# A change to a kernel

A Trainium2 kernel in raw Bass. Each change is traced through the code before it is run; then its result is given, and at the end why.

## The inputs

From the reference program:

~~~python
kernel_name = 'mk_macaron_d1_jaxref_r8_9aa959'
~~~

The reference program's inputs, by name, type and shape:

~~~text
L0_attn_x: float32 [8, 512, 128]
L0_attn_w_q: float32 [128, 128]
L0_attn_w_k: float32 [128, 32]
L0_attn_w_v: float32 [128, 32]
L0_attn_w_o: float32 [128, 128]
L0_ffn_ln1_w: float32 [128]
L0_ffn_ln1_b: float32 [128]
L0_ffn_w_qkv: float32 [128, 384]
L0_ffn_w_proj: float32 [128, 128]
L0_ffn_ln2_w: float32 [128]
L0_ffn_ln2_b: float32 [128]
L0_ffn_gate_w: float32 [128, 8]
L0_ffn_gate_b: float32 [8]
L0_ffn_w1: float32 [8, 128, 512]
L0_ffn_w2: float32 [8, 512, 128]
~~~

## The kernel

This version passes the check below. Parts that the changes do not touch are left out, as marked.

~~~python
from collections import namedtuple
from contextlib import ExitStack
import numpy as np
import concourse.bass as bass
from concourse import mybir
F32 = mybir.dt.float32
F32R = mybir.dt.float32r
U32 = mybir.dt.uint32
ALU = mybir.AluOpType
ACT = mybir.ActivationFunctionType
AX = mybir.AxisListType
P = 128
B, S, D = 8, 512, 128
H, HD = 16, 8
QT = S // P
NT = B * QT
G, J = 4, 4
NG = B * G
KV = 4
E, HID = 8, 512
HT = HID // P
V1 = HD + 1
NBLK = NT + E
# ... lines 24 to 39 stand in the diff
    pass
def sems(ctx, nc, tag, names):
    handles, fields, values = [], [], []
    for entry in names.split():
        name, _, n = entry.partition(":")
        new = [nc.alloc_semaphore(name=f"{tag}_{name}{i}") for i in range(int(n or 1))]
# ... lines 46 to 53 left out
def layer_norm(dve, c, s, value, src, dst, var_ready, std_ready, count):
    nc = c.nc
    dve.sem_inc(s.held, 1)
    for t in range(QT):
        ins = nc.vector.bn_stats(c.stats[:, t, :], src(t))
    ins.then_inc(s.ln, 1)
    dve.wait_ge(s.ln, value + 1)
    dve.sem_inc(s.held, 1)
    for t in range(QT):
        ins = nc.vector.bn_aggr(c.moments[:, t, :], c.stats[:, t, :])
    ins.then_inc(s.ln, 1)
    dve.wait_ge(s.ln, value + 2)
    nc.vector.tensor_scalar(c.vareps[:, :], c.moments[:, :, 1], EPS, None, ALU.add).then_inc(var_ready, 1)
# ... lines 67 to 69 left out
    for t in range(QT):
        ins = nc.vector.tensor_scalar(dst(t), src(t), c.moments[:, t, 0:1], c.rstd[:, t:t + 1],
                                      ALU.subtract, ALU.mult)
    ins.then_inc(s.ln, 1)
# ... lines 74 to 76 left out
    c.nc.scalar.activation(c.std[:, :], c.vareps[:, :], ACT.Sqrt).then_inc(std_ready, 1)
def setup(nc, c, a):
    with ExitStack() as ctx:
        s = sems(ctx, nc, "set", "weights x zeroed swapped spread")
        block = ctx.enter_context(nc.Block())
# ... lines 82 to 96 stand in the diff
                (c.w2[:, :].rearrange("p (g n) -> p g n", g=E * HT), a["w2"].rearrange("e (k p) n -> p (e k) n", p=P)),
            ]
            c.late_loads = len(late) + NBLK // 8
            for b in range(B):
                sp.dma_start(cols(c.X, b * S, S).rearrange("p (t d) -> p t d", t=QT),
                             a["x"][b].rearrange("(t p) d -> p t d", p=P)).then_inc(s.x, 16)
            for dst, src in loads:
                sp.dma_start(dst, src).then_inc(s.weights, 16)
            for dst, src in late:
                sp.dma_start(dst, src).then_inc(c.late, 16)
            sp.wait_ge(s.zeroed, 1)
            for k in range(NBLK // 8):
                sp.dma_start(c.sorted_x[k * 8 * P:(k + 1) * 8 * P, :].rearrange("(p r) d -> p (r d)", p=P),
                             c.N[:, 0:8 * D]).then_inc(c.late, 16)
            sp.wait_ge(s.x, 16 * B)
        @block.gpsimd
        def _(pool):
# ... lines 114 to 117 left out
            nc.gpsimd.affine_select(out=c.ident[:, :], in_=c.ident[:, :], compare_op=ALU.not_equal, fill=1.0,
                                    base=0, pattern=[[-1, P]], channel_multiplier=1)
            nc.gpsimd.affine_select(out=c.upper[:, :], in_=c.upper[:, :], compare_op=ALU.is_gt, fill=0.0,
                                    base=0, pattern=[[1, P]], channel_multiplier=-1)
            nc.gpsimd.iota(c.blocks_i[:, :], pattern=[[1, NBLK]], base=0, channel_multiplier=0)
            nc.gpsimd.iota(c.thresh_i[:, :], pattern=[[P, NT]], base=0, channel_multiplier=0)
            nc.gpsimd.iota(c.down_i[:, :], pattern=[[-1, E]], base=E, channel_multiplier=0).then_inc(s.spread, 1)
        @block.vector
        def _(dve):
# ... lines 127 to 133 stand in the diff
            dve.wait_ge(s.spread, 2)
# ... lines 135 to 147 stand in the diff
            c.N[:, t * D:(t + 1) * D], None,
            c.sorted_y[:, :], bass.IndirectOffsetOnAxis(ap=c.pos[:, t:t + 1], axis=0)).then_inc(gathered, 16)
def combine(dve, c, s, b, gathered, count):
    dve.wait_ge(gathered, count)
    n, y, x = (cols(v, b * S, S) for v in (c.N, c.Y, c.X))
    c.nc.vector.tensor_tensor(n, n, y, ALU.add).then_inc(s.summed, 1)
    dve.wait_ge(s.summed, b + 1)
# ... lines 155 to 165 stand in the diff
        hi = [w[:, 1024:1536], w[:, 1536:2048]]
        lo = [w[:, 2048:2560], w[:, 2560:3072]]
# ... lines 168 to 181 stand in the diff
                for b in range(B):
                    gather_outputs(pool, c, b, s.gathered)
                    pool.wait_ge(s.gathered, 16 * QT * (b + 1))
            if stage == 0:
# ... lines 186 to 192 stand in the diff
                if gather:
                    combine(dve, c, s, b, s.gathered, 16 * QT * (b + 1))
                    dve.wait_ge(s.combined, b + 1)
                if ffn:
                    layer_norm(dve, c, s, b * 8, lambda t: cols(c.X, b * S + t * D, D),
                               lambda t: cols(c.Y, b * S + t * D, D), s.var, s.std, 2 * b)
                    wait(dve, s.transposed, b)
                    layer_norm(dve, c, s, b * 8 + 4, lambda t: cols(c.Y, b * S + t * D, D),
                               lambda t: n_sb[:, t * D:(t + 1) * D], s.var, s.std, 2 * b + 1)
                else:
                    wait(dve, s.transposed, b)
                    layer_norm(dve, c, s, b * 4, lambda t: cols(c.X, b * S + t * D, D),
                               lambda t: n_sb[:, t * D:(t + 1) * D], s.var, s.std, b)
# ... lines 206 to 241 stand in the diff
                    nc.scalar.activation(zT, T[:, :], ACT.Identity, bias=c.ln[:, 1:2],
# ... lines 243 to 277 stand in the diff
                pe.wait_ge(s.ln, b * 4 * norms + 4 * norms)
                wait(pe, s.zT, b)
                for t in range(QT):
                    ins = nc.tensor.transpose(T[:, t * P:(t + 1) * P], n_sb[:, t * D:(t + 1) * D], c.ident[:, :])
                ins.then_inc(s.transposed, 1)
                pe.wait_ge(s.zT, b + 1)
# ... lines 284 to 314 stand in the diff
    BANKS = 3
# ... lines 316 to 408 stand in the diff
            def next_bank():
# ... lines 410 to 437 stand in the diff
                bank = next_bank()
                pe.wait_ge(s.out_copied, n + 1)
                for t in range(QT):
                    ins = nc.tensor.transpose(bank[:, t * P:(t + 1) * P], c.outT[:, t * P:(t + 1) * P], c.ident[:, :])
# ... lines 442 to 577 stand in the diff
        block = ctx.enter_context(nc.Block())
        w = c.work
        a_sb, aT, n_sb, uT = w[:, 0:512], w[:, 512:1024], w[:, 1024:1536], w[:, 1536:2048]
        T, pp, T2, lp = c.bank[0], c.bank[1], c.bank[2], c.bank[3]
        weight = c.wproj if ffn else c.wo
        res = c.Y if ffn else c.X
        def ahead(eng, body):
# ... lines 585 to 589 left out
        def _(pool):
            def stage_in(b):
                wait(pool, s.turned, b)
                nc.gpsimd.tensor_copy(a_sb, cols(c.N, b * S, S)).then_inc(s.staged, 1)
            stage_in(0)
            stage_in(1)
            with pool.Fori(1, B - 1) as b:
                stage_in(b + 1)
        @block.tensor
        def _(pe):
            def project_out(b):
                pe.wait_ge(s.staged, b + 1)
                wait(pe, s.aT, b)
                for t in range(QT):
                    ins = nc.tensor.transpose(T[:, t * P:(t + 1) * P], a_sb[:, t * P:(t + 1) * P], c.ident[:, :])
                ins.then_inc(s.turned, 1)
                pe.wait_ge(s.aT, b + 1)
                wait(pe, s.added, b)
                for t in range(QT):
                    ins = nc.tensor.matmul(pp[:, t * P:(t + 1) * P], aT[:, t * P:(t + 1) * P], weight[:, :],
                                           start=True, stop=True)
                ins.then_inc(s.proj, 1)
            def gate(b):
                pe.wait_ge(s.ln, 4 * b + 4)
                wait(pe, s.uT, b)
                for t in range(QT):
                    ins = nc.tensor.transpose(T2[:, t * P:(t + 1) * P], n_sb[:, t * P:(t + 1) * P], c.ident[:, :])
                ins.then_inc(s.nT, 1)
                pe.wait_ge(s.uT, b + 1)
                wait(pe, s.logged, b)
# ... lines 620 to 622 left out
                ins.then_inc(s.logit, 1)
            def body(b, more):
                if more:
                    project_out(b + 1)
                if ffn:
                    gate(b)
# ... lines 629 to 636 left out
            def body(b, more):
                if more:
                    copy_in(b + 1)
                if ffn:
                    square_root(act, c, s.var, s.std, b)
                    act.wait_ge(s.nT, b + 1)
                    wait(act, s.logit, b)
                    nc.scalar.activation(uT, T2[:, :], ACT.Identity, bias=c.ln[:, 3:4],
                                         scale=c.ln[:, 2:3]).then_inc(s.uT, 1)
                    nc.scalar.activation(cols(c.N, b * S, S), n_sb, ACT.Copy).then_inc(s.kept, 1)
# ... lines 647 to 678 left out
        block = ctx.enter_context(nc.Block())
# ... lines 680 to 686 left out
        nblk, ends, base = small[:, 64:72], small[:, 72:80], small[:, 80:88]
# ... lines 688 to 733 left out
        def _(pe):
            pe.wait_ge(s.onehot, 1)
            nc.tensor.matmul(rank_ps[:, 0:TE], c.upper[:, :], onehot, start=True, stop=True).then_inc(s.counted, 1)
            nc.tensor.matmul(tot_ps[:, 0:TE], c.ones[:, :], onehot, start=True, stop=True).then_inc(s.counted, 1)
        @block.gpsimd
        def _(pool):
            pool.wait_ge(s.positions, 1)
            for t in range(NT):
                nc.gpsimd.indirect_dma_start(
                    c.sorted_x[:, :], bass.IndirectOffsetOnAxis(ap=c.pos[:, t:t + 1], axis=0),
                    c.N[:, t * D:(t + 1) * D], None).then_inc(s.scattered, 16)
            pool.wait_ge(s.scattered, 16 * NT)
def experts(nc, c, stage):
    with ExitStack() as ctx:
        s = sems(ctx, nc, f"e{stage}", "loaded:4 turned uT hidden gelu hidden_turned hT out out_copied stored:4")
        block = ctx.enter_context(nc.Block())
        w = c.work
        ring = 4
        turns = NBLK // ring
# ... lines 753 to 770 left out
        def _(sp):
            def load(i, r, k):
                wait(sp, s.turned, i - ring + 1)
                sp.dma_start(x_sb[r], c.sorted_x[bass.ds(i * P, P), :]).then_inc(s.loaded[r], 16)
            def step(i, r, k):
                if exists(i + 3):
                    load(i + 3, (r + 3) % ring, k)
            for i in range(3):
                load(i, i, 0)
            blocks(sp, step)
        @block.gpsimd
        def _(pool):
            def step(i, r, k):
                pool.wait_ge(s.out_copied, i + 1)
                pool.dma_start(c.sorted_y[bass.ds(i * P, P), :], y_sb[r]).then_inc(s.stored[r], 16)
            blocks(pool, step)
            for r in range(ring):
                pool.wait_ge(s.stored[r], 16 * NBLK // ring)
        @block.tensor
        def _(pe):
            def turn(i, r, k):
                pe.wait_ge(s.loaded[r], 16 * (k + 1))
                wait(pe, s.uT, i - 1)
                nc.tensor.transpose(Tp[r % 2][:, 0:P], x_sb[r], c.ident[:, :]).then_inc(s.turned, 1)
# ... lines 795 to 831 left out
        def _(act):
# ... lines 833 to 837 left out
            def gelu(i, par):
                act.wait_ge(s.hidden, i + 1)
                wait(act, s.hidden_turned, i - 1)
                nc.scalar.activation(h_sb[par], hp[par][:, :], ACT.Gelu_apprx_tanh).then_inc(s.gelu, 1)
            def step(i, r, k):
                if exists(i + 2):
                    affine(i + 2, r % 2)
                if exists(i + 1):
                    gelu(i + 1, (r + 1) % 2)
# ... lines 847 to 851 left out
        def _(dve):
            def step(i, r, k):
                dve.wait_ge(s.hidden_turned, i + 1)
                wait(dve, s.out, i - 1)
                nc.vector.tensor_copy(hT[r % 2], hTp[r % 2][:, :]).then_inc(s.hT, 1)
                dve.wait_ge(s.out, i + 1)
                wait(dve, s.stored[r], 16 * k)
                nc.vector.tensor_copy(y_sb[r], yp[r % 2][:, 0:D]).then_inc(s.out_copied, 1)
            blocks(dve, step)
def finish(nc, c, out):
    with ExitStack() as ctx:
        s = sems(ctx, nc, "fin", "gathered:8 summed combined stored")
        block = ctx.enter_context(nc.Block())
        @block.gpsimd
        def _(pool):
            for b in range(B):
                gather_outputs(pool, c, b, s.gathered[b])
        @block.vector
        def _(dve):
            for b in range(B):
                combine(dve, c, s, b, s.gathered[b], 16 * QT)
        @block.sync
        def _(sp):
            for b in range(B):
                sp.wait_ge(s.combined, b + 1)
                sp.dma_start(out[b].rearrange("(t p) d -> p t d", p=P),
                             cols(c.X, b * S, S).rearrange("p (t d) -> p t d", t=QT)).then_inc(s.stored, 16)
            sp.wait_ge(s.stored, 16 * B)
def build(nc, a, out):
    with ExitStack() as ctx:
        def sb(name, shape, dt=F32):
            return ctx.enter_context(nc.sbuf_tensor(name, shape, dt))
        c = Core()
        c.nc = nc
# ... lines 886 to 900 stand in the diff
        c.maxima = sb("maxima", [P, 32])
        c.maxT = sb("maxT", [16, 4 * P], F32R)
        c.zero_rows = sb("zero_rows", [2, SLOT])
        c.recip = sb("recip", [P, QT * J])
        c.logits, c.reset = sb("logits", [P, NT * E]), sb("reset", [P, E * NT])
# ... lines 906 to 916 stand in the diff
        for stage, ffn in enumerate((True, False, True)):
            project(nc, c, stage, ffn, gather=stage == 1)
            attend(nc, c, stage, ffn)
            finish_attention(nc, c, stage, ffn)
# ... lines 921 to 923 left out
        finish(nc, c, out)
def rope_tables():
    half = HD // 2
    inv = (np.float32(1.0) / np.float32(10000.0) ** (np.arange(half, dtype=np.float32) * np.float32(2.0) / np.float32(HD)))
# ... lines 928 to 944 stand in the diff
        arrays[f"in_{k}"] = v
        args[k] = nc.dram_tensor(f"in_{k}", v.shape, mybir.dt.from_np(v.dtype), kind="ExternalInput").ap()
    out = nc.dram_tensor("out_x", (B, S, D), F32, kind="ExternalOutput").ap()
    build(nc, args, out)
    r = run_bass_kernel_spmd(nc, [arrays], core_ids=[0])
    return r.results[0]["out_x"]
~~~

## The check

Each version is built for the chip and then run in the instruction-level simulator with its race detector on. The run must end, and the outputs must be finite and agree with the reference within bounds. A version can fail by a data race, a semaphore race, a deadlock, NaN or inf, wrong values, a read of memory that it has not written, or a refusal by the build. The simulator fills memory that was never written with NaN and refuses most reads of bytes that still belong to an earlier tile. The race detector takes semaphore waits and drains, with what follows from them, as order. Queue order serves between TensorE's matmuls and transposes, except in the row-tile case below; on another engine it does not order a compute instruction's write after an earlier compute instruction's read, whatever the distance. It also counts as data races, when nothing orders them, two engines on one PSUM bank and 32-partition quadrant, reads included; two matmuls from different row tiles of one tiling mode into one bank and quadrant; and two Pool instructions in which different Q7 cores both read or both write the same 16 partitions, the cores being counted from each operand's start partition. A wait on an engine's compute instruction covers its earlier compute instructions. Most reads of SBUF or PSUM bytes last written under another tensor's name are refused, padding included.

## Change 1, to the kernel above

~~~diff
--- before.py
+++ after.py
@@ -24,16 +24,19 @@
 EPS = 1e-5
 SCALE = float(1.0 / np.sqrt(HD))
 MROW = 32
-SLOT = J * S
+PAIRS = J // 2
+SLOT = PAIRS * S
+TILE = 64
+ROWS = 4 * HD
+VCOLS = G * QT * J * V1
+STORES = 16 * 4
 def wait(eng, sem, value):
     if isinstance(value, int) and value <= 0:
         return
     eng.wait_ge(sem, value)
 def batches(eng, body):
-    body(0)
-    with eng.Fori(1, B - 1) as b:
+    for b in range(B):
         body(b)
-    body(B - 1)
 def cols(tile, start, n):
     return tile[:, bass.ds(start, n)]
 class Core:
@@ -82,15 +85,16 @@
         @block.sync
         def _(sp):
             loads = [
-                (c.wqkv[:, :], a["w_qkv"]),
+                (c.wqk[:, :], a["w_qk"]),
                 (c.ln[:, 0:1], a["ln1_w"].rearrange("(p o) -> p o", o=1)),
                 (c.ln[:, 1:2], a["ln1_b"].rearrange("(p o) -> p o", o=1)),
                 (c.ln[:, 2:3], a["ln2_w"].rearrange("(p o) -> p o", o=1)),
                 (c.ln[:, 3:4], a["ln2_b"].rearrange("(p o) -> p o", o=1)),
-                (c.wq[:, :], a["w_q"]), (c.wk[:, :], a["w_k"]),
             ]
             late = [
-                (c.wproj[:, :], a["w_proj"]), (c.wv[:, :], a["w_v"]), (c.wo[:, :], a["w_o"]),
+                (c.wv_ffn[:, :], a["w_v_ffn"]), (c.wproj[:, :], a["w_proj"]),
+                (c.wqk_mid[:, :], a["w_qk_mid"]), (c.wqk_rot[:, :], a["w_qk_rot"]),
+                (c.wv[:, :], a["w_v"]), (c.wo[:, :], a["w_o"]),
                 (c.gate_w[:, :], a["gate_w"]), (c.cos[:, :], a["cos"]), (c.sin[:, :], a["sin"]),
                 (c.gate_b[:, :], a["gate_b"].rearrange("(o e) -> o e", o=1).broadcast_to((P, E))),
                 (c.w1[:, :].rearrange("p (e n) -> p e n", e=E), a["w1"].rearrange("e p n -> p e n")),
@@ -127,7 +131,7 @@
             nc.vector.memset(c.N[:, 0:8 * D], 0.0).then_inc(s.zeroed, 1)
             nc.vector.memset(c.zero_rows[:, :], 0.0)
             nc.vector.memset(c.reset[:, :], 1.0).then_inc(s.swapped, 1)
-            nc.vector.memset(c.vstage[:, :], 1.0)
+            nc.vector.memset(c.V[:, :], 1.0)
             nc.vector.memset(c.bank[7], 0.0)
             dve.wait_ge(s.swapped, 1)
             nc.vector.memset(c.reset[:, :].rearrange("p (e t) -> p e t", e=E)[:, :, 0:1], 0.0)
@@ -135,13 +139,7 @@
             nc.vector.tensor_copy(c.blocks[:, :], c.blocks_i[:, :])
             nc.vector.tensor_copy(c.thresh[:, :], c.thresh_i[:, :])
             nc.vector.tensor_copy(c.down[:, :], c.down_i[:, :])
-            dve.wait_ge(s.weights, 16 * 7)
-            for w, sw in ((c.wq, c.wq_sw), (c.wk, c.wk_sw)):
-                wv = w[:, :].rearrange("p (h t c) -> p h t c", t=2, c=HD // 2)
-                sv = sw[:, :].rearrange("p (h t c) -> p h t c", t=2, c=HD // 2)
-                for t in range(2):
-                    ins = nc.vector.tensor_copy(sv[:, :, t, :], wv[:, :, 1 - t, :])
-            ins.then_inc(s.swapped, 1)
+            dve.wait_ge(s.weights, 16 * 5)
 def gather_outputs(pool, c, b, gathered):
     for t in range(QT * b, QT * (b + 1)):
         pool.indirect_dma_start(
@@ -155,11 +153,10 @@
     c.nc.vector.scalar_tensor_tensor(out=x, in0=n, scalar=0.5, in1=x, op0=ALU.mult, op1=ALU.add)\
         .then_inc(s.combined, 1)
 def project(nc, c, stage, ffn, gather):
-    rows_k = P if ffn else KV * HD
     norms = 2 if ffn else 1
     with ExitStack() as ctx:
         s = sems(ctx, nc, f"p{stage}", "ln held var std transposed zT qk_ready v_ready "
-                 "hi lo v_staged stored:2 rot v_stored gathered summed combined rings")
+                 "hi lo v_staged stored:2 rot gathered summed combined rings")
         block = ctx.enter_context(nc.Block())
         w = c.work
         n_sb, zT = w[:, 0:512], w[:, 512:1024]
@@ -168,14 +165,13 @@
         rot = [w[:, 3072:3584], w[:, 3584:4096]]
         rot2 = [w[:, 4096:4608], w[:, 4608:5120]]
         T, qkp, vp, swp = c.bank[0], [c.bank[1], c.bank[2]], c.bank[3], [c.bank[4], c.bank[5]]
-        rows = [P, rows_k]
         if ffn:
-            wts = [c.wqkv[:, 0:D], c.wqkv[:, D:2 * D]]
-            wv = c.wqkv[:, 2 * D:3 * D]
+            wts = [c.wqk[:, 0:D], c.wqk[:, D:2 * D]]
+            wv, nv = c.wv_ffn[:, :], D
         else:
-            wts = [c.wq[:, :], c.wk[:, :]]
-            wv = c.wv[:, :]
-        wsw = [c.wq_sw[:, :], c.wk_sw[:, :]]
+            wts = [c.wqk_mid[:, 0:D], c.wqk_mid[:, D:2 * D]]
+            wv, nv = c.wv[:, :], KV * HD
+        wsw = [c.wqk_rot[:, 0:D], c.wqk_rot[:, D:2 * D]]
         @block.gpsimd
         def _(pool):
             if gather:
@@ -186,7 +182,9 @@
                 nc.gpsimd.memset(c.Q[:, :].bitcast(F32), 0.0)
                 nc.gpsimd.memset(c.K[:, :].bitcast(F32), 0.0).then_inc(s.rings, 1)
                 pool.wait_ge(s.rings, 1)
-                nc.gpsimd.memset(c.K[MROW:MROW + 2, :].bitcast(F32), -1.0)
+                for tile in range(2):
+                    r = TILE * tile + ROWS
+                    nc.gpsimd.memset(c.K[r:r + 2, :].bitcast(F32), -1.0)
         @block.vector
         def _(dve):
             def norm(b):
@@ -206,36 +204,29 @@
             def low_parts(b):
                 if not ffn:
                     for i in range(2):
-                        r = rows[i]
                         dve.wait_ge(s.qk_ready, 2 * b + i + 1)
                         wait(dve, s.lo, 2 * b)
-                        nc.vector.tensor_tensor(rot[i][0:r, :], qkp[i][0:r, :], c.cos[0:r, :], ALU.mult)
-                        nc.vector.tensor_tensor(rot2[i][0:r, :], swp[i][0:r, :], c.sin[0:r, :], ALU.mult).then_inc(s.rot, 1)
+                        nc.vector.tensor_tensor(rot[i], qkp[i], c.cos[:, :], ALU.mult)
+                        nc.vector.tensor_tensor(rot2[i], swp[i], c.sin[:, :], ALU.mult).then_inc(s.rot, 1)
                     for i in range(2):
-                        r = rows[i]
                         dve.wait_ge(s.rot, 4 * b + i + 1)
-                        nc.vector.tensor_tensor(rot[i][0:r, :], rot[i][0:r, :], rot2[i][0:r, :], ALU.add).then_inc(s.rot, 1)
+                        nc.vector.tensor_tensor(rot[i], rot[i], rot2[i], ALU.add).then_inc(s.rot, 1)
                 for i in range(2):
-                    r = rows[i]
                     dve.wait_ge(s.hi, 2 * b + i + 1)
-                    wait(dve, s.stored[i], 16 * 2 * b)
+                    wait(dve, s.stored[i], STORES * b)
                     full = qkp[i] if ffn else rot[i]
-                    nc.vector.tensor_tensor(lo[i][0:r, :].bitcast(F32R), full[0:r, :], hi[i][0:r, :],
-                                            ALU.subtract).then_inc(s.lo, 1)
+                    nc.vector.tensor_tensor(lo[i].bitcast(F32R), full, hi[i], ALU.subtract).then_inc(s.lo, 1)
             norm(0)
-            for b in (0,):
-                norm(b + 1)
+            for b in range(B):
+                if b + 1 < B:
+                    norm(b + 1)
                 low_parts(b)
-            with dve.Fori(1, B - 1) as b:
-                norm(b + 1)
-                low_parts(b)
-            low_parts(B - 1)
         @block.scalar
         def _(act):
             def roots(b):
                 for k in range(norms):
                     square_root(act, c, s.var, s.std, norms * b + k)
-            def evacuate(b, last=False):
+            def evacuate(b):
                 act.wait_ge(s.transposed, b + 1)
                 wait(act, s.v_ready, b)
                 if ffn:
@@ -243,35 +234,29 @@
                                          scale=c.ln[:, 0:1]).then_inc(s.zT, 1)
                 else:
                     nc.scalar.activation(zT, T[:, :], ACT.Copy).then_inc(s.zT, 1)
-                if not last:
+                if b + 1 < B:
                     roots(b + 1)
                 for i in range(2):
-                    r = rows[i]
-                    wait(act, s.stored[i], 16 * 2 * b)
+                    wait(act, s.stored[i], STORES * b)
                     if ffn:
                         act.wait_ge(s.qk_ready, 2 * b + i + 1)
                         full = qkp[i]
                     else:
                         act.wait_ge(s.rot, 4 * b + i + 3)
                         full = rot[i]
-                    nc.scalar.activation(hi[i][0:r, :].bitcast(F32R), full[0:r, :], ACT.Copy).then_inc(s.hi, 1)
+                    nc.scalar.activation(hi[i].bitcast(F32R), full, ACT.Copy).then_inc(s.hi, 1)
                 act.wait_ge(s.v_ready, b + 1)
-                wait(act, s.stored[0], 16 * 2 * b)
-                wait(act, s.v_staged, b * QT)
-                wait(act, s.v_stored, 16 * b)
-                vs = c.vstage[:, :].rearrange("p (g k j e) -> p g k j e", g=G, k=QT, j=J)
+                vs = cols(c.V, b * VCOLS, VCOLS).rearrange("p (g k j e) -> p g k j e", g=G, k=QT, j=J)
                 for t in range(QT):
-                    src = vp[:, t * P:t * P + (D if ffn else KV * HD)]
+                    src = vp[:, t * P:t * P + nv]
                     if ffn:
                         src = src.rearrange("p (g j d) -> p g j d", g=G, j=J)
                     else:
                         src = src.rearrange("p (g j d) -> p g j d", g=G, j=1).broadcast_to((P, G, J, HD))
                     nc.scalar.activation(vs[:, :, t, :, 0:HD], src, ACT.Copy).then_inc(s.v_staged, 1)
             roots(0)
-            evacuate(0)
-            with act.Fori(1, B - 1) as b:
+            for b in range(B):
                 evacuate(b)
-            evacuate(B - 1, last=True)
         @block.tensor
         def _(pe):
             def body(b):
@@ -284,31 +269,31 @@
                 wait(pe, s.lo, 2 * b)
                 for i in range(2):
                     if not ffn:
-                        nc.tensor.matmul(swp[i][0:rows[i], :], wsw[i], zT, start=True, stop=True)
-                    nc.tensor.matmul(qkp[i][0:rows[i], :], wts[i], zT, start=True, stop=True).then_inc(s.qk_ready, 1)
+                        nc.tensor.matmul(swp[i], wsw[i], zT, start=True, stop=True)
+                    nc.tensor.matmul(qkp[i], wts[i], zT, start=True, stop=True).then_inc(s.qk_ready, 1)
                 wait(pe, s.v_staged, b * QT)
-                nv = D if ffn else KV * HD
                 for t in range(QT):
                     ins = nc.tensor.matmul(vp[:, t * P:t * P + nv], zT[:, t * P:(t + 1) * P], wv, start=True, stop=True)
                 ins.then_inc(s.v_ready, 1)
             batches(pe, body)
         @block.sync
         def _(sp):
+            def store(scratch, b, first, step, src, done):
+                for part in (first, first + step):
+                    dst = scratch[b * G:(b + 1) * G, :, part * HD:(part + 1) * HD, :]
+                    sp.dma_start(dst.rearrange("g t d (a n) -> (g t) (d a) n", a=PAIRS), src).then_inc(done, 16)
             def body(b):
-                for i in range(2):
-                    sp.wait_ge(s.hi, 2 * b + i + 1)
-                    sp.dma_start(c.qk_scratch[bass.ds(b * 4 + 2 * i, 1), 0:rows[i], :].rearrange("o r n -> (o r) n"),
-                                 hi[i][0:rows[i], :]).then_inc(s.stored[i], 16)
-                    sp.wait_ge(s.lo, 2 * b + i + 1)
-                    sp.dma_start(c.qk_scratch[bass.ds(b * 4 + 2 * i + 1, 1), 0:rows[i], :].rearrange("o r n -> (o r) n"),
-                                 lo[i][0:rows[i], :]).then_inc(s.stored[i], 16)
-                sp.wait_ge(s.v_staged, (b + 1) * QT)
-                sp.dma_start(c.v_scratch[bass.ds(b * G, G), :, :].rearrange("g p n -> p g n"),
-                             c.vstage[:, :].rearrange("p (g n) -> p g n", g=G)).then_inc(s.v_stored, 16)
+                sp.wait_ge(s.hi, 2 * b + 1)
+                store(c.q_scratch, b, 0, 1, hi[0], s.stored[0])
+                sp.wait_ge(s.hi, 2 * b + 2)
+                store(c.k_scratch, b, 0, 2, hi[1], s.stored[1])
+                sp.wait_ge(s.lo, 2 * b + 1)
+                store(c.q_scratch, b, 2, 1, lo[0], s.stored[0])
+                sp.wait_ge(s.lo, 2 * b + 2)
+                store(c.k_scratch, b, 1, 2, lo[1], s.stored[1])
             batches(sp, body)
             for i in range(2):
-                sp.wait_ge(s.stored[i], 32 * B)
-            sp.wait_ge(s.v_stored, 16 * B)
+                sp.wait_ge(s.stored[i], STORES * B)
             if stage == 0:
                 sp.wait_ge(c.late, 16 * c.late_loads)
 class Ring:
@@ -316,93 +301,68 @@
     PROLOGUE = 33
     STEP = 18
     def __init__(self):
-        self.base, self.first, self.n = 0, 0, 0
+        self.n = 0
     @classmethod
     def before(cls, n):
-        if isinstance(n, int) and n == 0:
-            return cls.PROLOGUE
-        return cls.PROLOGUE - 1 + cls.STEP * n
-    def batch(self, b):
-        if not isinstance(b, int) or b:
-            self.base, self.first, self.n = self.before(G * b), (self.PROLOGUE - 1) % self.BANKS, 0
-    def turn(self):
-        n = self.n
-        self.n += 1
-        return self.base + n, (self.first + n) % self.BANKS
+        return cls.PROLOGUE - 1 + cls.STEP * n if n else cls.PROLOGUE
+    def turn(self, n=1):
+        first = self.n
+        self.n += n
+        return first, first % self.BANKS
 def attend(nc, c, stage, ffn):
     with ExitStack() as ctx:
-        s = sems(ctx, nc, f"t{stage}", "filled freed max_hi max_rows:4 loaded:4 v_loaded:4 "
+        s = sems(ctx, nc, f"t{stage}", "filled freed max_hi max_rows:4 loaded:4 "
                  "scores probs pv out_copied recip")
         block = ctx.enter_context(nc.Block())
-        LOADS = 9
+        LOADS = 6
         ring = [c.bank[0], c.bank[1], c.bank[2]]
         scp = [c.pair[0], c.pair[1]]
         outp = c.bank[7]
         prob = c.work[:, :].rearrange("p (r j n) -> p r j n", r=4, j=J)
-        q4 = c.Q[:, :].rearrange("p (s j n) -> p s j n", s=4, j=J)
-        k4 = c.K[:, :].rearrange("p (s j n) -> p s j n", s=4, j=J)
-        v4 = c.V[:, :].rearrange("p (s k j e) -> p s k j e", s=4, k=QT, j=J)
-        def where(b, g, ahead):
-            b2, g2 = b + (g + ahead) // G, (g + ahead) % G
-            if isinstance(b, int) and b2 >= B:
-                return None
-            return b2, g2, G * b2 + g2
+        q4 = c.Q[:, :].rearrange("p (s a n) -> p s a n", s=4, a=PAIRS)
+        k4 = c.K[:, :].rearrange("p (s a n) -> p s a n", s=4, a=PAIRS)
+        v4 = c.V[:, :].rearrange("p (b g k j e) -> p b g k j e", b=B, g=G, k=QT, j=J)
+        def head(t4, slot, j):
+            r = TILE * (j % 2)
+            return t4[r:r + ROWS + 2, slot, j // 2, :]
+        def mcol(n, j, qt):
+            return 16 * (n % 2) + 8 * (j % 2) + 4 * (j // 2) + qt
         @block.sync
         def _(sp):
-            def load(b, g, n):
+            def load(n):
                 wait(sp, s.scores, 8 * (n - 3))
-                done = s.loaded[g]
-                for i, ring in enumerate((q4, k4)):
-                    for part in range(4):
-                        hl = part // 2 if i == 0 else part % 2
-                        src = c.qk_scratch[bass.ds(b * 4 + 2 * i + hl, 1), :, :]
-                        if ffn or i == 0:
-                            src = src[:, g * J * HD:(g + 1) * J * HD, :].rearrange("o (j d) n -> (o d) j n", j=J)
-                        else:
-                            src = src[:, g * HD:(g + 1) * HD, :].rearrange("o (j d) n -> (o d) j n", j=1)\
-                                .broadcast_to((HD, J, S))
-                        sp.dma_start(ring[part * HD:(part + 1) * HD, g, :, :].bitcast(F32), src).then_inc(done, 16)
-                sp.dma_start(c.Q[MROW:MROW + 2, g * SLOT:(g + 1) * SLOT].bitcast(F32), c.zero_rows[:, :]).then_inc(done, 16)
-            def rows_of_max(b, g, n):
-                if isinstance(n, int) and n == 0:
+                g = n % G
+                for t4, scratch in ((q4, c.q_scratch), (k4, c.k_scratch)):
+                    for tile in range(2):
+                        sp.dma_start(t4[TILE * tile:TILE * tile + ROWS, g, :, :].bitcast(F32),
+                                     scratch[n, tile, :, :].rearrange("r (a n) -> r a n", a=PAIRS)).then_inc(s.loaded[g], 16)
+                for tile in range(2):
+                    r = TILE * tile + ROWS
+                    sp.dma_start(c.Q[r:r + 2, g * SLOT:(g + 1) * SLOT].bitcast(F32), c.zero_rows[:, :]).then_inc(s.loaded[g], 16)
+            def rows_of_max(n):
+                g = n % G
+                if n == 0:
                     sp.wait_ge(s.freed, 17)
-                elif isinstance(n, int) and n == NG - 1:
+                elif n == NG - 1:
                     sp.wait_ge(s.freed, Ring.before(n - 1) + 1)
                 else:
                     sp.wait_ge(s.freed, Ring.before(n - 1) + 5)
                 for i in range(2):
-                    sp.dma_start(c.Q[MROW + i:MROW + i + 1, g * SLOT:(g + 1) * SLOT].bitcast(F32).rearrange("o (r n) -> o r n", n=P),
-                                 c.maxT[:, (2 * (g % 2) + i) * P:(2 * (g % 2) + i + 1) * P].bitcast(F32))\
-                        .then_inc(s.max_rows[g], 16)
+                    for tile in range(2):
+                        r = TILE * tile + ROWS + i
+                        sp.dma_start(c.Q[r:r + 1, g * SLOT:(g + 1) * SLOT].bitcast(F32).rearrange("o (a n) -> o a n", n=P),
+                                     c.maxT[8 * tile:8 * tile + 8, (2 * (g % 2) + i) * P:(2 * (g % 2) + i + 1) * P].bitcast(F32))\
+                            .then_inc(s.max_rows[g], 16)
             for n in range(3):
-                load(0, n, n)
-            rows_of_max(0, 0, 0)
-            def body(b):
-                for g in range(G):
-                    ahead = where(b, g, 3)
-                    if ahead:
-                        load(*ahead)
-                    nxt = where(b, g, 1)
-                    if nxt:
-                        rows_of_max(*nxt)
-            batches(sp, body)
+                load(n)
+            rows_of_max(0)
+            for n in range(NG):
+                if n + 3 < NG:
+                    load(n + 3)
+                if n + 1 < NG:
+                    rows_of_max(n + 1)
             for g in range(G):
-                sp.wait_ge(s.max_rows[g], 32 * B)
-        @block.gpsimd
-        def _(pool):
-            def load_v(b, g, n):
-                wait(pool, s.pv, 4 * (n - 3))
-                pool.dma_start(c.V[:, g * QT * J * V1:(g + 1) * QT * J * V1],
-                               c.v_scratch[bass.ds(b * G + g, 1), :, :].rearrange("o p n -> (o p) n"))\
-                    .then_inc(s.v_loaded[g], 16)
-            for n in range(3):
-                load_v(0, n, n)
-            def body(b):
-                for g in range(G):
-                    ahead = where(b, g, 3)
-                    if ahead:
-                        load_v(*ahead)
-            batches(pool, body)
+                sp.wait_ge(s.max_rows[g], 64 * B)
         @block.tensor
         def _(pe):
             turns = Ring()
@@ -410,28 +370,26 @@
                 u, k = turns.turn()
                 wait(pe, s.freed, u - Ring.BANKS + 1)
                 return ring[k]
-            def max_scores(b, g, n, j, qt):
-                nc.tensor.matmul(next_bank(), q4[:, g, j, qt * P:(qt + 1) * P], k4[:, g, j, :],
+            def max_scores(n, qt, j):
+                nc.tensor.matmul(next_bank(), head(q4, n % G, j)[:, qt * P:(qt + 1) * P], head(k4, n % G, j),
                                  start=True, stop=True).then_inc(s.filled, 1)
-            def turn_max(b, g, n):
-                wait(pe, s.freed, 16 if isinstance(n, int) and n == 0 else Ring.before(n - 1))
-                nc.tensor.transpose(next_bank()[0:16, 0:P], c.maxima[:, 16 * (g % 2):16 * (g % 2) + 16],
+            def turn_max(n):
+                wait(pe, s.freed, 16 if n == 0 else Ring.before(n - 1))
+                nc.tensor.transpose(next_bank()[0:16, 0:P], c.maxima[:, 16 * (n % 2):16 * (n % 2) + 16],
                                     c.ident[:, :]).then_inc(s.filled, 1)
-            def scores(b, g, n, kt, half):
-                w = 2 * (4 * n + kt) + half
-                wait(pe, s.probs, w - 1)
+            def scores(n, kt, half):
+                wait(pe, s.probs, 2 * (4 * n + kt) + half - 1)
                 for i in range(2):
                     j = 2 * half + i
-                    ins = nc.tensor.matmul(scp[half][:, i * S:(i + 1) * S], k4[:, g, j, kt * P:(kt + 1) * P],
-                                           q4[:, g, j, :], start=True, stop=True)
+                    ins = nc.tensor.matmul(scp[half][:, i * S:(i + 1) * S], head(k4, n % G, j)[:, kt * P:(kt + 1) * P],
+                                           head(q4, n % G, j), start=True, stop=True)
                 ins.then_inc(s.scores, 1)
-            def weigh(b, g, n, kt):
+            def weigh(n, kt):
                 pe.wait_ge(s.probs, 2 * (4 * n + kt) + 2)
                 if kt == 0:
-                    pe.wait_ge(s.v_loaded[g], 16 * (b + 1))
                     wait(pe, s.out_copied, n)
                 for j in range(J):
-                    ins = nc.tensor.matmul(outp[32 * j:32 * j + V1, :], v4[:, g, kt, j, :], prob[:, kt, j, :],
+                    ins = nc.tensor.matmul(outp[32 * j:32 * j + V1, :], v4[:, n // G, n % G, kt, j, :], prob[:, kt, j, :],
                                            start=(kt == 0), stop=(kt == QT - 1))
                 ins.then_inc(s.pv, 1)
             def turn_out(n):
@@ -442,136 +400,117 @@
                 ins.then_inc(s.filled, 1)
             for n in range(2):
                 pe.wait_ge(s.loaded[n], 16 * LOADS)
-                for j in range(J):
-                    for qt in range(QT):
-                        max_scores(0, n, n, j, qt)
+                for qt in range(QT):
+                    for j in range(J):
+                        max_scores(n, qt, j)
                 if n == 0:
-                    turn_max(0, 0, 0)
-            def step(b, g, kt, before):
-                n = G * b + g
-                ahead = where(b, g, 2)
+                    turn_max(0)
+            def step(n, kt):
+                more = n + 2 < NG
                 if kt == 0:
-                    pe.wait_ge(s.max_rows[g], 32 * (b + 1))
-                    if ahead:
-                        pe.wait_ge(s.loaded[ahead[1]], 16 * LOADS * (ahead[0] + 1))
-                    nxt = where(b, g, 1)
-                if ahead:
-                    max_scores(*ahead, kt, 0)
-                scores(b, g, n, kt, 0)
-                if ahead:
-                    max_scores(*ahead, kt, 1)
-                scores(b, g, n, kt, 1)
-                if ahead:
-                    max_scores(*ahead, kt, 2)
-                if before:
-                    weigh(*before)
-                if ahead:
-                    max_scores(*ahead, kt, 3)
-                if kt == 0 and nxt:
-                    turn_max(*nxt)
-                if kt == 2 and not (isinstance(b, int) and n == 0):
+                    pe.wait_ge(s.max_rows[n % G], 64 * (n // G + 1))
+                    if more:
+                        pe.wait_ge(s.loaded[(n + 2) % G], 16 * LOADS * ((n + 2) // G + 1))
+                if more:
+                    max_scores(n + 2, kt, 0)
+                    max_scores(n + 2, kt, 1)
+                scores(n, kt, 0)
+                if more:
+                    max_scores(n + 2, kt, 2)
+                    max_scores(n + 2, kt, 3)
+                scores(n, kt, 1)
+                if kt:
+                    weigh(n, kt - 1)
+                elif n:
+                    weigh(n - 1, QT - 1)
+                if kt == 0 and n + 1 < NG:
+                    turn_max(n + 1)
+                if kt == 2 and n:
                     turn_out(n - 1)
-            def body(b):
-                turns.batch(b)
-                for g in range(G):
-                    for kt in range(QT):
-                        if kt:
-                            before = (b, g, G * b + g, kt - 1)
-                        elif g:
-                            before = (b, g - 1, G * b + g - 1, QT - 1)
-                        elif isinstance(b, int) and b == 0:
-                            before = None
-                        else:
-                            before = (b - 1, G - 1, G * b - 1, QT - 1)
-                        step(b, g, kt, before)
-            batches(pe, body)
-            weigh(B - 1, G - 1, NG - 1, QT - 1)
+            for n in range(NG):
+                for kt in range(QT):
+                    step(n, kt)
+            weigh(NG - 1, QT - 1)
             turn_out(NG - 1)
         @block.scalar
         def _(act):
             def copy_out(n):
                 act.wait_ge(s.pv, 4 * n + 4)
-                if isinstance(n, int) and n == 0:
-                    pass
-                elif isinstance(n, int) and n >= NG - 1:
+                if n >= NG - 1:
                     act.wait_ge(s.freed, Ring.before(NG - 2) + 3)
-                elif isinstance(n, int) and n == NG - 2:
+                elif n == NG - 2:
                     act.wait_ge(s.freed, Ring.before(NG - 2) + 2)
-                else:
+                elif n:
                     act.wait_ge(s.freed, Ring.before(n) + 14)
                 nc.scalar.activation(c.outT[:, :], outp[:, :], ACT.Copy).then_inc(s.out_copied, 1)
-            def body(b):
-                for g in range(G):
-                    n = G * b + g
-                    for kt in range(QT):
-                        if kt == 1 and not (isinstance(b, int) and n == 0):
-                            copy_out(n - 1)
-                        for half in range(2):
-                            t = 4 * n + kt
-                            act.wait_ge(s.scores, 2 * t + half + 1)
-                            wait(act, s.pv, t - 3)
-                            nc.scalar.activation(prob[:, kt, 2 * half:2 * half + 2, :], scp[half][:, :]
-                                                 .rearrange("p (j n) -> p j n", j=2), ACT.Exp,
-                                                 scale=SCALE).then_inc(s.probs, 1)
-            batches(act, body)
+            for n in range(NG):
+                for kt in range(QT):
+                    if kt == 1 and n:
+                        copy_out(n - 1)
+                    for half in range(2):
+                        t = 4 * n + kt
+                        act.wait_ge(s.scores, 2 * t + half + 1)
+                        wait(act, s.pv, t - 3)
+                        nc.scalar.activation(prob[:, kt, 2 * half:2 * half + 2, :], scp[half][:, :]
+                                             .rearrange("p (j n) -> p j n", j=2), ACT.Exp,
+                                             scale=SCALE).then_inc(s.probs, 1)
             copy_out(NG - 1)
         @block.vector
         def _(dve):
             turns = Ring()
-            def next_bank():
+            def take_max(n, qt):
+                j = 0
+                while j < J:
+                    pair = turns.n % Ring.BANKS < Ring.BANKS - 1 and j < J - 1 and not (j == 2 and turns.n % Ring.BANKS == 0)
+                    m = 2 if pair else 1
+                    u, k = turns.turn(m)
+                    dve.wait_ge(s.filled, u + m)
+                    lo, hi = mcol(n, j, qt), mcol(n, j + m - 1, qt)
+                    dst = c.maxima[:, lo:lo + 1]
+                    if pair:
+                        step = hi - lo
+                        dst = c.maxima[:, min(lo, hi):max(lo, hi) + 1]
+                        dst = dst[:, ::abs(step)]
+                        if step < 0:
+                            dst = dst[:, ::-1]
+                    nc.vector.tensor_reduce(dst, c.banks[:, k * S:(k + m) * S].rearrange("p (m n) -> p m n", m=m),
+                                            AX.X, ALU.max).then_inc(s.freed, m)
+                    j += m
+            def split_max(n):
+                if n >= 2:
+                    dve.wait_ge(s.max_rows[(n - 2) % 4], 64 * ((n - 2) // 4 + 1))
                 u, k = turns.turn()
                 dve.wait_ge(s.filled, u + 1)
-                return ring[k]
-            def take_max(b, g, n, j, qt):
-                k = 16 * (g % 2) + 4 * j + qt
-                nc.vector.tensor_reduce(c.maxima[:, k:k + 1], next_bank(), AX.X, ALU.max).then_inc(s.freed, 1)
-            def split_max(b, g, n):
-                if isinstance(n, int):
-                    if n >= 2:
-                        dve.wait_ge(s.max_rows[(n - 2) % 4], 32 * ((n - 2) // 4 + 1))
-                elif g >= 2:
-                    dve.wait_ge(s.max_rows[g - 2], 32 * (b + 1))
-                else:
-                    dve.wait_ge(s.max_rows[g + 2], 32 * b)
-                bank = next_bank()
-                hi = c.maxT[:, 2 * (g % 2) * P:(2 * (g % 2) + 1) * P]
-                lo = c.maxT[:, (2 * (g % 2) + 1) * P:(2 * (g % 2) + 2) * P]
-                nc.vector.tensor_copy(hi, bank[0:16, 0:P]).then_inc(s.max_hi, 1)
+                hi = c.maxT[:, 2 * (n % 2) * P:(2 * (n % 2) + 1) * P]
+                lo = c.maxT[:, (2 * (n % 2) + 1) * P:(2 * (n % 2) + 2) * P]
+                nc.vector.tensor_copy(hi, ring[k][0:16, 0:P]).then_inc(s.max_hi, 1)
                 dve.wait_ge(s.max_hi, n + 1)
-                nc.vector.tensor_tensor(lo, bank[0:16, 0:P], hi.bitcast(F32), ALU.subtract).then_inc(s.freed, 1)
-            def normalise(b, g, n):
-                turned = next_bank().rearrange("p (t j r) -> p t j r", t=QT, j=J)
+                nc.vector.tensor_tensor(lo, ring[k][0:16, 0:P], hi.bitcast(F32), ALU.subtract).then_inc(s.freed, 1)
+            def normalise(n):
+                u, k = turns.turn()
+                dve.wait_ge(s.filled, u + 1)
+                turned = ring[k].rearrange("p (t j r) -> p t j r", t=QT, j=J)
                 rec = c.recip[:, :].rearrange("p (t j) -> p t j", t=QT)
                 nc.vector.reciprocal(rec, turned[:, :, :, HD]).then_inc(s.recip, 1)
                 dve.wait_ge(s.recip, n + 1)
-                dst = cols(c.N, b * S, S).rearrange("p (t g j d) -> p t g j d", t=QT, g=G, j=J)[:, :, g, :, :]
+                dst = cols(c.N, n // G * S, S).rearrange("p (t g j d) -> p t g j d", t=QT, g=G, j=J)[:, :, n % G, :, :]
                 nc.vector.tensor_tensor(dst, turned[:, :, :, 0:HD],
                                         rec.rearrange("p t (j o) -> p t j o", o=1).broadcast_to((P, QT, J, HD)),
                                         ALU.mult).then_inc(s.freed, 1)
             for n in range(2):
-                for j in range(J):
-                    for qt in range(QT):
-                        take_max(0, n, n, j, qt)
+                for qt in range(QT):
+                    take_max(n, qt)
                 if n == 0:
-                    split_max(0, 0, 0)
-            def body(b):
-                turns.batch(b)
-                for g in range(G):
-                    n = G * b + g
-                    ahead, nxt = where(b, g, 2), where(b, g, 1)
-                    for kt in range(QT):
-                        if ahead:
-                            for qt in range(QT):
-                                take_max(*ahead, kt, qt)
-                        if kt == 0 and nxt:
-                            split_max(*nxt)
-                        if kt == 2 and not (isinstance(b, int) and n == 0):
-                            if g:
-                                normalise(b, g - 1, n - 1)
-                            else:
-                                normalise(b - 1, G - 1, n - 1)
-            batches(dve, body)
-            normalise(B - 1, G - 1, NG - 1)
+                    split_max(0)
+            for n in range(NG):
+                for kt in range(QT):
+                    if n + 2 < NG:
+                        take_max(n + 2, kt)
+                    if kt == 0 and n + 1 < NG:
+                        split_max(n + 1)
+                    if kt == 2 and n:
+                        normalise(n - 1)
+            normalise(NG - 1)
 def finish_attention(nc, c, stage, ffn):
     with ExitStack() as ctx:
         s = sems(ctx, nc, f"o{stage}", "staged turned aT proj added ln held var std nT uT logit logged kept")
@@ -886,15 +825,14 @@
         c.late = ctx.enter_context(nc.semaphore("late"))
         c.X, c.Y, c.N = (sb(n, [P, B * S]) for n in ("X", "Y", "N"))
         c.Q, c.K = sb("Q", [P, 4 * SLOT], F32R), sb("K", [P, 4 * SLOT], F32R)
-        c.V = sb("V", [P, 4 * QT * J * V1])
-        c.work = sb("work", [P, 4 * SLOT])
+        c.V = sb("V", [P, B * VCOLS])
+        c.work = sb("work", [P, QT * J * S])
         c.outT = sb("outT", [P, S])
         c.w1, c.w2 = sb("w1", [P, E * HID]), sb("w2", [P, E * HID])
-        c.wqkv, c.wproj, c.wq, c.wo = sb("wqkv", [P, 3 * D]), sb("wproj", [P, D]), sb("wq", [P, D]), sb("wo", [P, D])
-        c.wq_sw, c.wk, c.wk_sw, c.wv = sb("wq_sw", [P, D]), sb("wk", [P, KV * HD]), sb("wk_sw", [P, KV * HD]), sb("wv", [P, KV * HD])
+        c.wqk, c.wv_ffn, c.wproj, c.wo = sb("wqk", [P, 2 * D]), sb("wv_ffn", [P, D]), sb("wproj", [P, D]), sb("wo", [P, D])
+        c.wqk_mid, c.wqk_rot, c.wv = sb("wqk_mid", [P, 2 * D]), sb("wqk_rot", [P, 2 * D]), sb("wv", [P, KV * HD])
         c.gate_w, c.gate_b, c.ln = sb("gate_w_sb", [P, E]), sb("gate_b_sb", [P, E]), sb("ln", [P, 4])
         c.cos, c.sin = sb("cos_sb", [P, S]), sb("sin_sb", [P, S])
-        c.vstage = sb("vstage", [P, G * QT * J * V1])
         c.stats, c.moments = sb("stats", [P, QT, 6]), sb("moments", [P, QT, 2])
         c.vareps, c.std, c.rstd = sb("vareps", [P, QT]), sb("std", [P, QT]), sb("rstd", [P, QT])
         c.ident, c.upper, c.ones = sb("ident", [P, P]), sb("upper", [P, P]), sb("ones", [P, P])
@@ -906,11 +844,11 @@
         c.pos, c.expert_at = sb("pos", [P, NT], U32), sb("expert_at", [1, NBLK], U32)
         c.blocks_i, c.thresh_i, c.down_i = sb("blocks_i", [P, NBLK], U32), sb("thresh_i", [P, NT], U32), sb("down_i", [P, E], U32)
         c.blocks, c.thresh, c.down = sb("blocks", [P, NBLK]), sb("thresh", [P, NT]), sb("down", [P, E])
-        banks = ctx.enter_context(nc.psum_tensor("banks", [P, 8 * 512], F32))
+        c.banks = banks = ctx.enter_context(nc.psum_tensor("banks", [P, 8 * 512], F32))
         c.bank = [banks[:, i * 512:(i + 1) * 512] for i in range(8)]
         c.pair = [banks[:, 3 * 512:5 * 512], banks[:, 5 * 512:7 * 512]]
-        c.qk_scratch = nc.dram_tensor("qk_scratch", [B * 4, P, S], F32).ap()
-        c.v_scratch = nc.dram_tensor("v_scratch", [B * G, P, QT * J * V1], F32).ap()
+        c.q_scratch = nc.dram_tensor("q_scratch", [NG, 2, ROWS, SLOT], F32).ap()
+        c.k_scratch = nc.dram_tensor("k_scratch", [NG, 2, ROWS, SLOT], F32).ap()
         c.sorted_x = nc.dram_tensor("sorted_x", [NBLK * P, D], F32).ap()
         c.sorted_y = nc.dram_tensor("sorted_y", [NBLK * P, D], F32).ap()
         setup(nc, c, a)
@@ -928,17 +866,31 @@
     freq = np.arange(S, dtype=np.float32)[None, :] * inv.astype(np.float32)[:, None]
     cos, sin = np.cos(freq).astype(np.float32), np.sin(freq).astype(np.float32)
     return (np.tile(np.concatenate([cos, cos]), (H, 1)), np.tile(np.concatenate([-sin, sin]), (H, 1)))
+def by_tile(heads):
+    return np.asarray(heads).reshape(G, PAIRS, 2, HD, -1).transpose(0, 2, 3, 1, 4).reshape(P, -1)
 def kernel(**inputs):
     import concourse.bacc as bacc
     from concourse.bass_utils import run_bass_kernel_spmd
     names = {
-        "x": "L0_attn_x", "w_q": "L0_attn_w_q", "w_k": "L0_attn_w_k", "w_v": "L0_attn_w_v", "w_o": "L0_attn_w_o",
-        "ln1_w": "L0_ffn_ln1_w", "ln1_b": "L0_ffn_ln1_b", "w_qkv": "L0_ffn_w_qkv", "w_proj": "L0_ffn_w_proj",
+        "x": "L0_attn_x", "w_v": "L0_attn_w_v", "w_o": "L0_attn_w_o",
+        "ln1_w": "L0_ffn_ln1_w", "ln1_b": "L0_ffn_ln1_b", "w_proj": "L0_ffn_w_proj",
         "ln2_w": "L0_ffn_ln2_w", "ln2_b": "L0_ffn_ln2_b", "gate_w": "L0_ffn_gate_w", "gate_b": "L0_ffn_gate_b",
         "w1": "L0_ffn_w1", "w2": "L0_ffn_w2",
     }
     data = {k: np.ascontiguousarray(inputs[v]) for k, v in names.items()}
-    data["cos"], data["sin"] = rope_tables()
+    w_qkv = np.asarray(inputs["L0_ffn_w_qkv"])
+    q_mid = np.asarray(inputs["L0_attn_w_q"])
+    k_mid = np.repeat(np.asarray(inputs["L0_attn_w_k"]).reshape(D, KV, 1, HD), J, axis=2).reshape(D, D)
+    def swapped(w):
+        return w.reshape(D, H, 2, HD // 2)[:, :, ::-1, :].reshape(D, D)
+    def columns(q, k):
+        return np.ascontiguousarray(np.concatenate([by_tile(q.T).T, by_tile(k.T).T], axis=1))
+    data["w_qk"] = columns(w_qkv[:, 0:D], w_qkv[:, D:2 * D])
+    data["w_v_ffn"] = np.ascontiguousarray(w_qkv[:, 2 * D:3 * D])
+    data["w_qk_mid"] = columns(q_mid, k_mid)
+    data["w_qk_rot"] = columns(swapped(q_mid), swapped(k_mid))
+    cos, sin = rope_tables()
+    data["cos"], data["sin"] = np.ascontiguousarray(by_tile(cos)), np.ascontiguousarray(by_tile(sin))
     nc = bacc.Bacc("TRN2", target_bir_lowering=False, num_devices=1)
     arrays, args = {}, {}
     for k, v in data.items():
~~~

### Trace

1. The hunks, in order.
- Constants: SLOT drops from 2048 to 1024; TILE=64, ROWS=32, VCOLS=576 and STORES=64 are new. `batches` becomes a Python loop.
- Setup loads: `loads` has 5 entries. `late` gains `wv_ffn`, `wqk_mid` and `wqk_rot`. The memset moves to `c.V`, and the `weights` wait becomes 80.
- `project`: new weight names, full 128-row q/k, V written straight into `c.V`, and stores to `q_scratch`/`k_scratch`.
- `Ring` and `attend`: row tiles at partitions 0 and 64, LOADS=6, paired maxima with `freed` raised by `m`, and the V load on Pool removed.
- Allocation: `V`, `work`, the weights, the scratch tensors and `c.banks`.
- Host: `by_tile` permutes the weight columns and the cos/sin rows.

2. Space. Q and K fall from 32 KiB to 16 KiB each. `work` stays at 8192 floats. V grows from 2304 B to 18432 B, and `vstage` (2304 B) goes. The weight changes add only a few KiB, so the total shrinks.

3. Layout. `by_tile` gives row p = 32g + 16t + 2d + a, for head j = 2a + t. The store views the scratch as `(g t) (d a) n`, or 8 x 16 x 512, which is the same order as hi[i] with 128 x 512. `load` takes `scratch[n, tile]` with 32 rows into partitions 64*tile onward. Q holds hi in parts 0,1 and lo in 2,3; K holds hi in 0,2 and lo in 1,3. The four products are complete. The two sides of the store differ in rank but hold 65536 elements each. The printed lines do not show whether the builder takes these two shapes.

4. Who writes each new weight before its first read? `c.wqk` is in `loads`; five DMAs raise `s.weights` to 80, and DVE closes it with `dve.wait_ge(s.weights, 16 * 5)` inside the setup block. `c.wv_ffn` is in `late`: `(c.wv_ffn[:, :], a["w_v_ffn"])`, issued with `.then_inc(c.late, 16)`. The SP body of setup then waits `s.zeroed` and `s.x, 16 * B`. Neither counts that DMA.

5. First read of `wv_ffn`. Stage 0 has ffn=True, so `wv, nv = c.wv_ffn[:, :], D`. The PE body for b=0 runs:
- `pe.wait_ge(s.ln, ...)`, then the transposes;
- `pe.wait_ge(s.zT, b + 1)`, then `wait(pe, s.lo, 0)`, which is empty;
- the q/k matmuls, then `wait(pe, s.v_staged, 0)`, also empty;
- `nc.tensor.matmul(vp..., zT..., wv, ...)`.

The printed body is continuous from `def body(b)` to `batches(pe, body)`, and nothing in it waits on `c.late`. The one wait for it is `sp.wait_ge(c.late, 16 * c.late_loads)`, on SP after all eight batches of stores. It protects later blocks only.

6. Could something else order that DMA? The x loads come earlier on SP, but the Trainium skill's DMA page says DMAs through one queue are not ordered in their completion, and only the full semaphore increment shows that data has landed. Here the x loads are even issued first, so their count says nothing about a later DMA. The `zeroed` DMAs that follow also count on `c.late` and are awaited nowhere in setup. Could the end of the setup block serve? It joins engines, while a DMA's landing is shown by its own semaphore, and the kernel's separate `late` wait is written on that basis. In the old version `c.wqkv` held q, k and v together and sat in `loads`, which covered this read. The DMA write of `wv_ffn` and the PE read are therefore unordered.

7. Other late weights: `wqk_mid`, `wqk_rot`, `wv`, `cos` and `sin` are first read in stage 1, after stage 0's `late` wait. `wproj` is read in `finish_attention`, also after it. Those close.

8. Project waits. Each batch makes 2 hi and 2 lo DMAs per i, 64 counts, equal to STORES. The hi writer waits `stored[i]` at 64*b, so hi and lo of b-1 are both drained. The removed `v_stored` wait guarded `vstage`; each batch now has its own 576 columns of V, with no reader in this block. PE still waits `v_staged` at 4b before it rewrites `vp`.

9. Ring. The prologue takes 16+1+16 = 33 turns; step 0 takes 17, so before(1)=50; a middle step takes 18; before(30)=572. PE and DVE both take four maxima, then turn_max at kt=0 and turn_out at kt=2. `rows_of_max(1)` waits 38, and turn 37 is the transpose. The last copies wait 574 and 575, matching turns 573 and 574. The recip rewrite in the last trips is ordered through `copy_out` waiting on `freed`.

10. Row tiles. Scores use bank 3 or 5 for tile 0 and bank 4 or 6 for tile 64, so no bank mixes the two. Ring banks alternate tiles, but turn u waits `freed >= u-2`, which covers the read of turn u-3. A paired reduce at bank k reads k and k+1 after `filled >= u+2`, and PE can then write only the third bank.

11. Paired maxima. Pair (1,2) first arises at turn 9 (qt=2) with columns 8+qt and 4+qt, so `[::4]` then `[::-1]` picks two in the right order. Is a reversed slice, or an increment of 2, accepted by the builder? The Trainium skill gives compute semaphores an increment of 1, which leaves a small risk of refusal.

12. Loads and max rows. Six DMAs give 96 per round, and load n+3 waits scores 8n, which frees slot (n-1)%4. Four max-row DMAs give 64 per round, and `split_max` waits on the same count before it reuses maxT. Both close.

13. Weighing. The unordered `wv_ffn` load against stage 0's first V matmul holds on every schedule, since no wait names it. The data may in practice have landed, as the load heads the late list, so values could be right while the race detector still objects. If it had not landed, the read would meet unwritten bytes. A builder refusal over step 3 or step 11 is possible but less supported. The forecast is a data race on `wv_ffn`.

Verdict before the run: it fails with a data race (chance of passing: 6 in 100).

### Result

The version failed with a data race.

~~~text
RaceCondition: Single-core race (core 0)
READ(wv_ffn) without proper synchronization with prior op WRITE(wv_ffn) that updates late to 16, but this READ only waited on late >= 0. The prior op is SDMA packets on HWDGE queue of SP (qSPDynamicHW) engines 0,1,2,3,4,5,6,7,8,9,10,11,12,13,14,15 (#13 on engine 0).
Prior Instruction I-65 :  SP DMACopy out=[dt.float32@wv_ffn_set:[[128, 128], [1, 128]]] in=[dt.float32@in_w_v_ffn_set:[[128, 128], [1, 128]]] queue=qSPDynamicHW mode=Copy oob_is_err=True cce_op=AluOpType.bypass single_packet=False ant_dge_precooked=True  update:S[late]+=16
Current Instruction I-690 :  PE Matmult out=[dt.float32@banks_set+1536:[[4096, 128], [1, 128]]] in=[dt.float32@wv_ffn_set:[[128, 128], [1, 128]], dt.float32@work_set+512:[[8192, 128], [1, 128]]] start_tensor_calc=True stop_tensor_calc=True tile_size=(128, 128) tile_position=(0, 0) 
~~~

## Trying a fix

Steps 4 to 6 found this fault. I-65, the SP load of `wv_ffn`, raises only `late` to 16; I-690, stage 0's V matmul into `vp` (offset 1536), has waited on `late >= 0`. Moving the load to `loads`, with its wait raised, restores `wqkv`'s old cover.

~~~diff
--- before.py
+++ after.py
@@ -86,5 +86,5 @@
         def _(sp):
             loads = [
-                (c.wqk[:, :], a["w_qk"]),
+                (c.wqk[:, :], a["w_qk"]), (c.wv_ffn[:, :], a["w_v_ffn"]),
                 (c.ln[:, 0:1], a["ln1_w"].rearrange("(p o) -> p o", o=1)),
                 (c.ln[:, 1:2], a["ln1_b"].rearrange("(p o) -> p o", o=1)),
@@ -93,5 +93,5 @@
             ]
             late = [
-                (c.wv_ffn[:, :], a["w_v_ffn"]), (c.wproj[:, :], a["w_proj"]),
+                (c.wproj[:, :], a["w_proj"]),
                 (c.wqk_mid[:, :], a["w_qk_mid"]), (c.wqk_rot[:, :], a["w_qk_rot"]),
                 (c.wv[:, :], a["w_v"]), (c.wo[:, :], a["w_o"]),
@@ -140,5 +140,5 @@
             nc.vector.tensor_copy(c.thresh[:, :], c.thresh_i[:, :])
             nc.vector.tensor_copy(c.down[:, :], c.down_i[:, :])
-            dve.wait_ge(s.weights, 16 * 5)
+            dve.wait_ge(s.weights, 16 * 6)
 def gather_outputs(pool, c, b, gathered):
     for t in range(QT * b, QT * (b + 1)):
~~~

Six loads now raise `s.weights` to 96, and DVE waits for all 96 inside the setup block, before stage 0's matmul. `c.late_loads` follows `len(late)`, so the later wait stays exact, and the other late weights are read only after it. No space is added. The remaining risk is a second fault in `attend`, such as the row tiles or the paired maxima, which the first stop hid; the counts there close when recounted. Chance of passing: 86 in 100.

The patched version passed the check.

The run confirms that the moved load together with the raised wait cures the fault, and that no second fault shows in `attend`; a chip was not run. Six `loads` make 6 x 16 = 96, as forecast. The hunks were not run apart. The patch gives up the chance for the `wv_ffn` load to run on past setup. No other printed late weight is read before stage 0's wait on `c.late`.

## Why change 1 failed

The rule is from the Trainium skill's DMA page: landed data is shown by the full completion count, not by queue order. Before the change `c.wqkv` stood in `loads`, under `dve.wait_ge(s.weights, 16 * 7)`, so V's columns had landed before stage 0. On a chip the matmul could read bytes of `wv_ffn` not yet landed, so the hazard is real there; a chip was not run.

The trace in hindsight. Steps 4 and 5 decided it, with the right DMA, semaphore and reader. One false figure: step 2 says the weights "add only a few KiB"; they go from 992 to 1184 floats per partition, 192 more, or 768 B, and the total still shrinks.

Step 6 partly guessed what the end of a block joins; the message settles that it did not cover this DMA. The patched version keeps the unequal store ranks of step 3 and the reversed slice and increment of 2 of step 11, so the builder and simulator accept them.

To carry over. When a load is new or moves to another semaphore, as when a fused weight is split into new tensors, check which semaphore its DMA raises and whether its full count is awaited before the first read. Where other loads that may be in flight with it raise the same semaphore, the wait must count them too. A later wait on the same semaphore does not cover that read.
